# A change to a kernel

A Trainium2 kernel in raw Bass. Each change is traced through the code before it is run; then its result is given, and at the end why.

## The inputs

From the reference program:

~~~python
kernel_name = 'mk_conv_seq_d1_conv_nchw256_db4037'
_drawn_inputs = setup_inputs
def setup_inputs(seed: int = 0):
    np.random.seed(seed)
    _w = jnp.asarray
    def _rec_inputs():
        import jax
        import jax.numpy as jnp
        _gk = jax.random.key(seed)
        x = -7.109e-05 + 0.9999 * jax.random.normal(jax.random.fold_in(_gk, 1), (16, 256, 128, 128), jnp.float32)
        return x
    x = _rec_inputs()
    def _L0_conv_setup():
        import jax, jax.numpy as jnp
        import numpy as np
        EPS = 1e-12
        NUM_CLASSES = 80
        def _l2_normalize(x, axis):
            n = jnp.sqrt(jnp.sum(x * x, axis=axis, keepdims=True))
            return x / jnp.maximum(n, EPS)
        key = jax.random.key(seed)
        k1, k2, k3, k4 = jax.random.split(key, 4)
        B, C, H, W = (16, 256, 128, 128)
        N = NUM_CLASSES
        features = jax.random.normal(k1, (B, C, H, W), dtype=jnp.float32)
        centroids = jax.random.normal(k2, (N, C), dtype=jnp.float32)
        fc_w = jax.random.normal(k3, (C, C, 1, 1), dtype=jnp.float32) * 0.02
        fc_b = jax.random.normal(k4, (C,), dtype=jnp.float32) * 0.01
        return {'features': features, 'centroids': centroids, 'fc_w': fc_w, 'fc_b': fc_b}
    _L0_conv_all = _L0_conv_setup()
    _L0_conv_in = {k: v for k, v in _L0_conv_all.items() if k in ('centroids', 'fc_w', 'fc_b', )}
    del _L0_conv_all
    return {
        "x": x,
        "L0_conv_centroids": _L0_conv_in["centroids"],
        "L0_conv_fc_w": _L0_conv_in["fc_w"],
        "L0_conv_fc_b": _L0_conv_in["fc_b"],
    }
def setup_inputs(seed=0):
    import zlib
    import numpy as np
    out = dict(_drawn_inputs(seed))
    spreads = {}
    factors = {}
    for name, (base, spread) in spreads.items():
        noise = np.random.default_rng([zlib.crc32(name.encode()), seed]).standard_normal(out[name].shape)
        drawn = base * np.exp(spread * noise) if base else spread * noise
        out[name] = jnp.asarray(drawn.astype(out[name].dtype))
    for name, factor in factors.items():
        out[name] = (out[name] * factor).astype(out[name].dtype)
    return out
~~~

## The kernel

This version passes the check below.

~~~python
from contextlib import ExitStack
import concourse.bass as bass
from concourse import mybir
FP32 = mybir.dt.float32
FP32R = mybir.dt.float32r
BF16 = mybir.dt.bfloat16
I32 = mybir.dt.int32
U32 = mybir.dt.uint32
ALU = mybir.AluOpType
ACT = mybir.ActivationFunctionType
AX_X = mybir.AxisListType.X
EPS = 1e-12
def centre_smoothing_conv_kernel(nc, x, centroids, fc_w, fc_b, out):
    B, C, H, W = x.shape
    N = centroids.shape[0]
    O = fc_w.shape[0]
    P = 128
    KC = C // P
    OC = O // P
    PIX = 512
    T = PIX // P
    BLOCKS = H * W // PIX
    U = 4
    GROUPS = BLOCKS // U
    CX = C + 2
    TOTAL = B * BLOCKS
    ROWS = BLOCKS - 1
    GATHER = BLOCKS
    DELTA = BLOCKS + 1
    BLEND = BLOCKS + 2
    CONV = BLOCKS + 3
    STORE = BLOCKS + 4
    RING = BLOCKS + 4
    RING_GROUPS = RING // U
    x_v = x.rearrange("b (k p) h w -> b p k (h w)", p=P)
    out_v = out.rearrange("b (k p) h w -> b p k (h w)", p=P)
    table = nc.dram_tensor("centre_table", [N, C], FP32, kind="Internal").ap()
    ctx = ExitStack()
    with ctx:
        def sb(name, shape, dt=FP32):
            return ctx.enter_context(nc.sbuf_tensor(name, shape, dt))
        def pb(name, shape, dt=FP32):
            return ctx.enter_context(nc.psum_tensor(name, shape, dt))
        def sem(name):
            return ctx.enter_context(nc.semaphore(name))
        image = sb("image", [P, RING, T, C])
        index = sb("index", [P, RING, T], U32)
        stage = sb("stage", [P, 2, KC, PIX])
        x_hi = sb("x_hi", [P, T, CX], FP32R)
        x_lo = sb("x_lo", [P, T, C], FP32R)
        mask = sb("mask", [P, 2, T, N], FP32R)
        order = sb("order", [P, T, N], BF16)
        top = sb("top", [P, T])
        found = sb("found", [P, T, 8], U32)
        rows = sb("rows", [P, U, T], U32)
        blend = sb("blend", [P, U, T, C])
        square = sb("square", [P, T, C], BF16)
        distance = sb("distance", [P, 2, T])
        alpha = sb("alpha", [P, 2, T])
        y_hi = sb("y_hi", [P, KC, PIX], FP32R)
        y_lo = sb("y_lo", [P, KC, PIX], FP32R)
        result = sb("result", [P, 2, OC, PIX])
        centre = sb("centre", [N, C])
        count = sb("count", [N, 2])
        class_t = sb("class_t", [P, KC, N])
        w_hi = sb("w_hi", [P, KC, O], FP32R)
        w_lo = sb("w_lo", [P, KC, O], FP32R)
        bias = sb("bias", [P, OC])
        ident = sb("ident", [P, P])
        norm = sb("norm", [N, 6])
        cent_in = blend[0:N, 0, 0, :]
        cent_sq = blend[0:N, 1, 0, :]
        w_in = blend[:, 2, 0:KC, :]
        order_i = blend[:, 3].rearrange("p t c -> p (t c)")[:, 0:T * N].bitcast(I32)
        xt_ps = pb("xt_ps", [P, T, C])
        yt_ps = pb("yt_ps", [P, KC, PIX])
        conv_ps = pb("conv_ps", [P, OC, PIX])
        sim_bank = pb("sim_bank", [P, PIX])
        sim_ps = sim_bank[:, 0:T * N].rearrange("p (t n) -> p t n", t=T)
        sum_bank = pb("sum_bank", [P, PIX])
        sum_ps = sum_bank[0:N, 0:CX]
        hot = x_hi[:, :, :].rearrange("p t c -> p (t c)")[0:N, 0:PIX]
        parts = x_lo[0:N, 0:2, :]
        pick_ps = (xt_ps[:, 0, :], xt_ps[:, 2, :])
        w_ps = conv_ps[:, 0, :].rearrange("p (k c) -> p k c", k=KC)
        s_const = sem("s_const")
        s_cent = sem("s_cent")
        s_in = sem("s_in")
        s_one = sem("s_one")
        s_setup_act = sem("s_setup_act")
        s_setup_dve = sem("s_setup_dve")
        s_setup_pe = sem("s_setup_pe")
        s_load = [sem(f"s_load{n}") for n in range(U)]
        s_gather = [sem(f"s_gather{n}") for n in range(U)]
        s_store = [sem(f"s_store{n}") for n in range(2)]
        s_table = sem("s_table")
        s_rows = sem("s_rows")
        s_sim = sem("s_sim")
        s_xt = sem("s_xt")
        s_top = sem("s_top")
        s_found = sem("s_found")
        s_mask = sem("s_mask")
        s_index = sem("s_index")
        s_kept = sem("s_kept")
        s_hi = sem("s_hi")
        s_lo = sem("s_lo")
        s_sum = sem("s_sum")
        s_cchain = sem("s_cchain")
        s_centre = sem("s_centre")
        s_delta = sem("s_delta")
        s_dist = sem("s_dist")
        s_alpha = sem("s_alpha")
        s_y = sem("s_y")
        s_yt = sem("s_yt")
        s_y_hi = sem("s_y_hi")
        s_y_lo = sem("s_y_lo")
        s_conv = sem("s_conv")
        s_result = sem("s_result")
        s_part = sem("s_part")
        s_class = sem("s_class")
        s_turned = sem("s_turned")
        s_hot = sem("s_hot")
        s_pick = sem("s_pick")
        block = ctx.enter_context(nc.Block())
        def done(n, each=1):
            return (n + 1) * each
        def landed(n):
            return (n + 1) * 16
        def behind(b, j, u, lag):
            least = lambda v, low: v if isinstance(v, int) else low
            return least(b, 2) * BLOCKS + least(j, 1) * U + u >= lag
        def live(b, j, u, lag):
            if not isinstance(b, int):
                return True
            if isinstance(j, int):
                return 0 <= b * BLOCKS + j * U + u - lag < TOTAL
            if b == 0:
                return lag < U
            return b < B or lag >= BLOCKS
        def schedule(eng, step, end_in_full=False, apart=1, last_apart=False):
            def group(b, j):
                for u in range(U):
                    step(b, j, u)
            def image_steps(b, end=GROUPS):
                for j in range(apart):
                    group(b, j)
                with eng.Fori(apart, end) as j:
                    group(b, j)
            image_steps(0)
            image_steps(1)
            with eng.Fori(2, B - 1 if last_apart else B) as b:
                image_steps(b)
            if last_apart:
                image_steps(B - 1, GROUPS - 1)
                group(B - 1, GROUPS - 1)
            if end_in_full:
                for j in range(GROUPS):
                    group(B, j)
            else:
                image_steps(B)
            group(B, GROUPS)
        def nth(b, j, u):
            return b * BLOCKS + j * U + u
        def alone(b, j, u):
            return live(b, j, u, 0) and not live(b, j, u, CONV)
        def closes(b, j, u):
            return isinstance(j, int) and j == 0 and u == 0 and live(b, j, u, 1)
        def taken(b, j, u):
            return live(b, j, u, 0) and live(b, j, u, CONV + 1)
        def takes(b, j, u):
            last = isinstance(b, int) and b == B - 1 and isinstance(j, int) and j == GROUPS - 1 and u == U - 1
            return live(b, j, u, 0) and live(b, j, u, CONV) and not last
        def first_image(b):
            return isinstance(b, int) and b == 0
        def opens(b, j, u):
            return first_image(b) and isinstance(j, int) and j == 0 and u == 0
        def tail(b, j, u):
            return not live(b, j, u, 0)
        def picks(b, j, u):
            return tail(b, j, u) and live(b, j, u, BLEND) and not (isinstance(j, int) and j == 0 and u < 2)
        def turns(b, j, u):
            return tail(b, j, u) and u == 1 and not (isinstance(j, int) and j == GROUPS)
        def picked(j, u):
            return j * U + u - 1
        def stage_of(b, u):
            if first_image(b) and u >= 2:
                return blend[:, u].rearrange("p t c -> p (t c)").rearrange("p (k n) -> p k n", k=KC)
            return stage[:, u % 2]
        def xt_of(b, j, u):
            if alone(b, j, u) and u % 2:
                return yt_ps[:, :, :].rearrange("p k n -> p (k n)").rearrange("p (t c) -> p t c", t=T)
            return xt_ps[:, :, :]
        def sim_of(b, j, u):
            if alone(b, j, u) and u % 2:
                return conv_ps[:, 1, 0:T * N].rearrange("p (t n) -> p t n", t=T)
            return sim_ps
        def entry(b, j, u):
            return tail(b, j, u) and isinstance(j, int) and j == 0 and u == 0
        def pairs(b, j, u):
            return tail(b, j, u) and live(b, j, u, BLEND) and not entry(b, j, u)
        def alpha_done(b, j, u, half):
            n = nth(b, j, u) - BLEND
            return 2 * n - (TOTAL - DELTA) + half + 1 if pairs(b, j, u) else done(n)
        def before(b, j, u):
            if u:
                return b, j, u - 1
            if isinstance(j, int) and j == 0:
                return (b - 1 if isinstance(b, int) else b), GROUPS - 1, U - 1
            return b, (j - 1 if isinstance(j, int) else j), U - 1
        def ring_group(b, j, ahead=0):
            return (b * GROUPS + j + ahead) % RING_GROUPS
        def blend_place(b, j, u):
            return ring_group(b, j) * U + u + 2 if u < 2 else ring_group(b, j, 1) * U + u - 2
        def delta_place(b, j, u):
            return ring_group(b, j, 1) * U + u - 1 if u else ring_group(b, j) * U + U - 1
        def rows_place(b, j, u):
            return ring_group(b, j, 1) * U + u + 1 if u + 1 < U else ring_group(b, j, 2) * U
        @block.sync
        def _(sp):
            sp.dma_start(cent_in, centroids).then_inc(s_cent, 16)
            def store(b2, j2, u2):
                sp.wait_ge(s_result, done(nth(b2, j2, u2), OC))
                sp.dma_start(out_v[b2, :, :, bass.ds((j2 * U + u2) * PIX, PIX)], result[:, u2 % 2]
                             ).then_inc(s_store[u2 % 2], 16)
            def step(b, j, u):
                i = nth(b, j, u)
                if live(b, j, u, 0) and live(b, j, u, STORE + 2):
                    if isinstance(j, int) and j * U + u < U + 2:
                        store(b - 2, GROUPS - 2 + (j * U + u + 2) // U, (u + 2) % U)
                    else:
                        store(b - 1, j - 2 + (u + 2) // U, (u + 2) % U)
                if live(b, j, u, 0):
                    lag = U if first_image(b) else 2
                    if behind(b, j, u, lag):
                        sp.wait_ge(s_xt, done(i - lag))
                    elif u >= 2:
                        sp.wait_ge(s_const, 5)
                        sp.wait_ge(s_setup_pe, 2)
                    sp.dma_start(stage_of(b, u), x_v[b, :, :, bass.ds((j * U + u) * PIX, PIX)]).then_inc(s_load[u], 16)
                if opens(b, j, u):
                    sp.dma_start(w_in, fc_w.rearrange("(k p) c h w -> p k (c h w)", p=P)).then_inc(s_in, 16)
                    sp.dma_start(bias[:, :], fc_b.rearrange("(k p) -> p k", p=P),
                                 allow_slow_non_contiguous=True).then_inc(s_in, 16)
                if tail(b, j, u) and isinstance(j, int) and j == 0:
                    if u == 0:
                        store(b - 2, GROUPS - 1 - 1, U - 2)
                        store(b - 2, GROUPS - 1 - 1, U - 1)
                    store(b - 2, GROUPS - 1, u)
                elif tail(b, j, u):
                    store(b - 1, j - 1, u)
            schedule(sp, step, apart=2)
            for slot in range(2):
                sp.wait_ge(s_store[slot], landed(TOTAL // 2 - 1))
        @block.gpsimd
        def _(pool):
            nc.gpsimd.memset(ident[:, :], 0.0).then_inc(s_const, 1)
            pool.wait_ge(s_const, 1)
            nc.gpsimd.affine_select(out=ident[:, :], in_=ident[:, :], compare_op=ALU.not_equal, fill=1.0, base=0,
                                    pattern=[[-1, P]], channel_multiplier=1).then_inc(s_const, 1)
            nc.gpsimd.iota(order_i, pattern=[[0, T], [1, N]], base=0, channel_multiplier=0).then_inc(s_const, 1)
            pool.wait_ge(s_const, 3)
            nc.gpsimd.tensor_copy(order[:, :, :].rearrange("p t n -> p (t n)"), order_i).then_inc(s_const, 1)
            nc.gpsimd.memset(x_hi[:, :, C:CX].bitcast(FP32), 1.0).then_inc(s_const, 1)
            def step(b, j, u):
                i = nth(b, j, u)
                n = i - GATHER
                gathers = live(b, j, u, GATHER)
                fresh = isinstance(j, int) and j == 0 and u == 0 and gathers
                ahead = (u + 1) % U
                direct = tail(b, j, u) and not fresh
                if gathers:
                    if direct:
                        pool.wait_ge(s_index, done(n))
                    elif behind(b, j, u, GATHER + 1):
                        pool.wait_ge(s_rows, done(n, 2))
                    if behind(b, j, u, GATHER + U):
                        pool.wait_ge(s_yt, done(n - U, KC))
                    elif u >= 2:
                        pool.wait_ge(s_xt, done(BLOCKS - U + u))
                    if fresh:
                        if behind(b, j, u, GATHER + 1):
                            pool.wait_ge(s_gather[U - 1], landed(T * GROUPS * (b - 1) - 1))
                        pool.wait_ge(s_centre, b)
                if gathers and not behind(b, j, u, GATHER + 1):
                    pool.wait_ge(s_index, 1)
                    nc.gpsimd.tensor_copy(rows[:, 0, :], index[:, 0, :]).then_inc(s_rows, 2)
                    pool.wait_ge(s_rows, 2)
                if gathers and not direct:
                    if behind(b, j, u, ROWS + U):
                        pool.wait_ge(s_gather[ahead], landed(T * ((b * GROUPS + j) - GROUPS + (u + 1) // U) - 1))
                    else:
                        pool.wait_ge(s_index, done(i - ROWS))
                    kept = index[:, bass.ds(rows_place(b, j, u), 1)].rearrange("p a t -> p (a t)")
                    if fresh:
                        nc.gpsimd.tensor_copy(rows[:, ahead, 0:T // 2], kept[:, 0:T // 2]).then_inc(s_rows, 1)
                        pool.wait_ge(s_const, 5)
                        pool.dma_start(table, centre[:, :]).then_inc(s_table, 16)
                        pool.wait_ge(s_table, landed(b - 1))
                        nc.gpsimd.tensor_copy(rows[:, ahead, T // 2:T], kept[:, T // 2:T]).then_inc(s_rows, 1)
                    else:
                        nc.gpsimd.tensor_copy(rows[:, ahead, :], kept).then_inc(s_rows, 2)
                if gathers:
                    pool.wait_ge(s_const, 5)
                    place = index[:, n % RING] if direct else rows[:, u]
                    for t in range(T - 1 if tail(b, j, u) else T):
                        pool.indirect_dma_start(blend[:, u, t, :], None, table,
                                                bass.IndirectOffsetOnAxis(place[:, t:t + 1], 0)
                                                ).then_inc(s_gather[u], 16)
            schedule(pool, step, end_in_full=True)
        @block.scalar
        def _(act):
            act.wait_ge(s_one, 1)
            nc.scalar.activation(norm[:, 5:6], norm[:, 5:6], ACT.Sqrt)
            act.wait_ge(s_cent, 16)
            nc.scalar.activation(cent_sq, cent_in, ACT.Square, accum_out=norm[:, 0:1]).then_inc(s_setup_act, 1)
            act.wait_ge(s_setup_act, 1)
            nc.scalar.activation(norm[:, 1:2], norm[:, 0:1], ACT.Sqrt).then_inc(s_setup_act, 1)
            nc.scalar.activation(norm[:, 4:5], norm[:, 0:1], ACT.Exp, scale=-1.0).then_inc(s_hi, 1)
            act.wait_ge(s_setup_pe, 2)
            nc.scalar.activation(w_hi[:, :, :], w_ps, ACT.Copy).then_inc(s_setup_act, 1)
            def weigh(b, j, u, lag):
                n = nth(b, j, u) - lag
                slot = (u - lag) % U
                act.wait_ge(s_delta, done(n))
                halves = 2 if lag == BLEND else 1
                for half in range(halves):
                    part = slice(half * T // halves, (half + 1) * T // halves)
                    for t in range(part.start, part.stop):
                        nc.scalar.activation(square[:, t], blend[:, slot, t], ACT.Square,
                                             accum_out=distance[:, slot % 2, t:t + 1]).then_inc(s_dist, 1)
                    act.wait_ge(s_dist, done(n, T) - T + part.stop)
                    if half == 0 and behind(b, j, u, lag + 2):
                        act.wait_ge(s_y, done(n - 2))
                    nc.scalar.activation(alpha[:, slot % 2, part], distance[:, slot % 2, part], ACT.Exp,
                                         scale=-1.0 / C).then_inc(s_alpha, 1)
            def keep_index(b, j, u):
                i = nth(b, j, u)
                act.wait_ge(s_found, done(i))
                if behind(b, j, u, RING):
                    act.wait_ge(s_rows, done(i - RING, 2))
                nc.scalar.activation(index[:, bass.ds(ring_group(b, j) * U + u, 1)].rearrange("p a t -> p (a t)"),
                                     found[:, :, 0], ACT.Copy).then_inc(s_index, 1)
            def step(b, j, u):
                i = nth(b, j, u)
                if live(b, j, u, STORE):
                    n = i - STORE
                    if behind(b, j, u, STORE + 2):
                        act.wait_ge(s_store[u % 2], landed((b * GROUPS + j) * 2 + u // 2 - STORE // 2 - 1))
                    for o in range(OC):
                        act.wait_ge(s_conv, done(n, OC) - OC + o + 1)
                        nc.scalar.activation(result[:, u % 2, o], conv_ps[:, o], ACT.Relu,
                                             bias=bias[:, o:o + 1]).then_inc(s_result, 1)
                if closes(b, j, u):
                    act.wait_ge(s_cchain, b * 2)
                    if behind(b, j, u, BLOCKS + 1):
                        act.wait_ge(s_table, landed(b - 2))
                    nc.scalar.activation(centre[:, :], sum_ps[:, 0:C], ACT.Copy, scale=count[:, 1:2]).then_inc(s_centre, 1)
                if live(b, j, u, CONV):
                    n = i - CONV
                    if behind(b, j, u, CONV + 1):
                        act.wait_ge(s_conv, done(n - 1, OC))
                    for k in range(KC):
                        act.wait_ge(s_yt, done(n, KC) - KC + k + 1)
                        nc.scalar.activation(y_hi[:, k], yt_ps[:, k], ACT.Copy).then_inc(s_y_hi, 1)
                if closes(b, j, u) and tail(b, j, u):
                    act.wait_ge(s_centre, b)
                    nc.scalar.activation(parts[:, 0], centre[:, :], ACT.Copy).then_inc(s_part, 1)
                if pairs(b, j, u):
                    weigh(b, j, u, BLEND)
                if turns(b, j, u):
                    act.wait_ge(s_turned, j + 1)
                    if not (isinstance(j, int) and j == 0):
                        act.wait_ge(s_pick, picked(j, u))
                    nc.scalar.activation(hot, sim_bank[0:N, :], ACT.Copy).then_inc(s_hot, 1)
                if taken(b, j, u):
                    keep_index(b, j, u)
                if live(b, j, u, 0):
                    act.wait_ge(s_xt, done(i))
                    if behind(b, j, u, RING):
                        act.wait_ge(s_y, done(i - RING))
                    nc.scalar.activation(image[:, bass.ds(ring_group(b, j) * U + u, 1)].rearrange("p a t c -> p (a t) c"),
                                         xt_of(b, j, u), ACT.Copy).then_inc(s_kept, 1)
                    if behind(b, j, u, 1):
                        act.wait_ge(s_sum, done(i - 1))
                    nc.scalar.activation(x_hi[:, :, 0:C], xt_of(b, j, u), ACT.Copy).then_inc(s_hi, 1)
                    if not taken(b, j, u):
                        keep_index(b, j, u)
                    if live(b, j, u, DELTA):
                        weigh(b, j, u, DELTA)
            schedule(act, step)
        @block.vector
        def _(dve):
            squared, root, r, s = (norm[:, n:n + 1] for n in range(4))
            steps = [0]
            def then(ins):
                steps[0] += 1
                ins.then_inc(s_setup_dve, 1)
                dve.wait_ge(s_setup_dve, steps[0])
            nc.vector.memset(norm[:, 5:6], 1.0).then_inc(s_one, 1)
            dve.wait_ge(s_setup_act, 2)
            then(nc.vector.tensor_scalar(root, root, EPS, None, ALU.max))
            then(nc.vector.reciprocal(r, root))
            then(nc.vector.tensor_tensor(s, squared, r, ALU.mult))
            then(nc.vector.tensor_tensor(s, s, root, ALU.add))
            then(nc.vector.tensor_scalar(s, s, 0.5, EPS, ALU.mult, ALU.max))
            then(nc.vector.reciprocal(r, s))
            then(nc.vector.tensor_scalar(cent_sq, cent_in, r, None, ALU.mult))
            dve.wait_ge(s_setup_pe, 1)
            then(nc.vector.tensor_copy(class_t[:, :, :], sim_ps[:, 0:KC, :]))
            dve.wait_ge(s_const, 5)
            def per_class(v):
                return v.unsqueeze(2).to_broadcast([P, T, N])
            def kept(place):
                return image[:, bass.ds(place, 1)].rearrange("p a t c -> p (a t) c")
            def differences(b, j, u, lag, place):
                slot = (u - lag) % U
                group_of = (b * GROUPS + j) - RING_GROUPS + (u - lag + RING) // U
                dve.wait_ge(s_gather[slot], landed(T * (group_of + 1) - 1))
                dve.wait_ge(s_kept, done(nth(b, j, u) - lag))
                nc.vector.tensor_tensor(blend[:, slot], blend[:, slot], kept(place), ALU.subtract).then_inc(s_delta, 1)
            def picked_differences(b, j, u):
                slot = (u + 2) % U
                place = kept(blend_place(b, j, u))
                dve.wait_ge(s_gather[slot], landed(T * GROUPS * (B - 1) + (T - 1) * (j + (u + 2) // U) - 1))
                nc.vector.tensor_tensor(blend[:, slot, 0:T - 1], blend[:, slot, 0:T - 1], place[:, 0:T - 1], ALU.subtract)
                dve.wait_ge(s_pick, picked(j, u))
                nc.vector.tensor_tensor(blend[:, slot, T - 1], pick_ps[u % 2], place[:, T - 1], ALU.subtract).then_inc(s_delta, 1)
            def rests(b, j, u):
                n = nth(b, j, u) - CONV
                if behind(b, j, u, CONV + 1):
                    dve.wait_ge(s_conv, done(n - 1, OC))
                for k in range(KC):
                    dve.wait_ge(s_y_hi, done(n, KC) - KC + k + 1)
                    nc.vector.tensor_tensor(y_lo[:, k], yt_ps[:, k], y_hi[:, k].bitcast(FP32),
                                            ALU.subtract).then_inc(s_y_lo, 1)
            def maximum(n, tile, copied):
                dve.wait_ge(s_sim, done(n))
                if copied:
                    dve.wait_ge(s_index, done(n - 1))
                nc.vector.reduce_max(top[:, :], tile, AX_X).then_inc(s_top, 1)
            def search(n, tile):
                dve.wait_ge(s_const, 5)
                dve.wait_ge(s_top, done(n))
                for t in range(T):
                    last = nc.vector.max_index(found[:, t, :], top[:, t:t + 1].to_broadcast([P, 8]), tile[:, t, :])
                last.then_inc(s_found, 1)
            def counts(b, j, u):
                dve.wait_ge(s_sum, done(nth(b, j, u) - 1))
                nc.vector.tensor_scalar(count[:, 0:1], sum_ps[:, C:C + 1], 1.0, None, ALU.max).then_inc(s_cchain, 1)
                dve.wait_ge(s_cchain, b * 2 - 1)
                nc.vector.reciprocal(count[:, 1:2], count[:, 0:1]).then_inc(s_cchain, 1)
            def step(b, j, u):
                i = nth(b, j, u)
                if live(b, j, u, 1):
                    dve.wait_ge(s_hi, done(i))
                    if behind(b, j, u, 2):
                        dve.wait_ge(s_sum, done(i - 2))
                    nc.vector.tensor_tensor(x_lo[:, :, :], xt_of(*before(b, j, u)), x_hi[:, :, 0:C].bitcast(FP32),
                                            ALU.subtract).then_inc(s_lo, 1)
                if pairs(b, j, u):
                    if picks(b, j, u):
                        picked_differences(b, j, u)
                    else:
                        differences(b, j, u, BLEND, blend_place(b, j, u))
                if live(b, j, u, CONV) and tail(b, j, u) and not entry(b, j, u):
                    rests(b, j, u)
                if closes(b, j, u) and not live(b, j, u, BLEND):
                    counts(b, j, u)
                if live(b, j, u, 0):
                    if not taken(b, j, u):
                        maximum(i, sim_of(b, j, u), behind(b, j, u, 1))
                        search(i, sim_of(b, j, u))
                    dve.wait_ge(s_found, done(i))
                    if behind(b, j, u, 2):
                        dve.wait_ge(s_sum, done(i - 2))
                    nc.vector.tensor_tensor(mask[:, u % 2], order[:, :, :], per_class(found[:, :, 0]), ALU.is_equal).then_inc(s_mask, 1)
                if opens(b, j, u):
                    dve.wait_ge(s_setup_act, 3)
                    then(nc.vector.tensor_tensor(w_lo[:, :, :], w_ps, w_hi[:, :, :].bitcast(FP32), ALU.subtract))
                if live(b, j, u, BLEND):
                    slot = (u + 2) % U
                    dve.wait_ge(s_alpha, alpha_done(b, j, u, 0))
                    place = kept(blend_place(b, j, u))
                    for t in range(T):
                        if t == T // 2 and pairs(b, j, u):
                            dve.wait_ge(s_alpha, alpha_done(b, j, u, 1))
                        if t == T // 2 and closes(b, j, u):
                            counts(b, j, u)
                        last = nc.vector.scalar_tensor_tensor(blend[:, slot, t], blend[:, slot, t], alpha[:, u % 2, t:t + 1],
                                                              place[:, t], ALU.mult, ALU.add)
                    last.then_inc(s_y, 1)
                if live(b, j, u, CONV) and (live(b, j, u, 0) or entry(b, j, u)):
                    rests(b, j, u)
                late = isinstance(j, int) and j == 0 and u == 1
                if takes(b, j, u):
                    maximum(i + 1, sim_ps, True)
                    if late:
                        search(i + 1, sim_ps)
                if live(b, j, u, 0) and live(b, j, u, DELTA):
                    differences(b, j, u, DELTA, delta_place(b, j, u))
                if takes(b, j, u) and not late:
                    search(i + 1, sim_ps)
                if closes(b, j, u) and tail(b, j, u):
                    dve.wait_ge(s_part, 1)
                    nc.vector.tensor_tensor(parts[:, 1], centre[:, :], parts[:, 0].bitcast(FP32), ALU.subtract).then_inc(s_part, 1)
                if u == 0 and turns(b, j, 1):
                    if not (isinstance(j, int) and j == 0):
                        dve.wait_ge(s_turned, j)
                    four = index[:, bass.ds(ring_group(b - 1, j) * U, U), T - 1:T].rearrange("p a t -> p (a t)")
                    nc.vector.tensor_tensor(mask[:, 0], order[:, :, :], per_class(four), ALU.is_equal).then_inc(s_class, 1)
            schedule(dve, step, last_apart=True)
        @block.tensor
        def _(pe):
            pe.wait_ge(s_const, 2)
            for n in range(8):
                nc.tensor.matmul(yt_ps[:, 0, 0:P], ident[:, :], ident[:, :], start=True, stop=True)
            pe.wait_ge(s_const, 5)
            pe.wait_ge(s_setup_dve, 7)
            for k in range(KC):
                last = nc.tensor.transpose(sim_ps[:, k, :], cent_sq[:, k * P:(k + 1) * P], ident[0:N, 0:N])
            last.then_inc(s_setup_pe, 1)
            pe.wait_ge(s_setup_dve, 8)
            def add_to_sums(u, first, t, part):
                return nc.tensor.matmul(sum_ps if part is x_hi else sum_ps[:, 0:C], mask[:, (u + 1) % 2, t, :], part[:, t, :],
                                        start=(first and t == 0 and part is x_hi), stop=False, skip_group_check=True)
            def before_sums(b, j, u):
                i = nth(b, j, u)
                first = isinstance(j, int) and j == 0 and u == 1
                if first and behind(b, j, u, BLOCKS):
                    pe.wait_ge(s_centre, b)
                pe.wait_ge(s_mask, done(i - 1))
                pe.wait_ge(s_lo, done(i - 1))
                return first
            def sums(b, j, u):
                if live(b, j, u, 1):
                    first = before_sums(b, j, u)
                    for t in range(T):
                        for part in (x_hi, x_lo):
                            last = add_to_sums(u, first, t, part)
                    last.then_inc(s_sum, 1)
            def similarity(tile, place, t, k):
                return nc.tensor.matmul(tile[:, t, :], place[:, k, t * P:(t + 1) * P], class_t[:, k, :],
                                        start=(k == 0), stop=(k == KC - 1))
            def pick(b, j, u):
                pe.wait_ge(s_part, 2)
                pe.wait_ge(s_hot, j + (u + 2) // U)
                if isinstance(j, int) and j == 0:
                    pe.wait_ge(s_lo, TOTAL)
                else:
                    pe.wait_ge(s_delta, done(nth(b, j, u) - BLEND - 2))
                place = (u + 2) % U
                for h in range(2):
                    last = nc.tensor.matmul(pick_ps[u % 2], hot[:, place * P:(place + 1) * P], parts[:, h],
                                            start=(h == 0), stop=(h == 1))
                last.then_inc(s_pick, 1)
            def turn(j):
                pe.wait_ge(s_class, j + 1)
                if isinstance(j, int) and j == 0:
                    pe.wait_ge(s_found, TOTAL)
                else:
                    pe.wait_ge(s_hot, j)
                for q in range(U):
                    last = nc.tensor.transpose(sim_bank[0:N, q * P:(q + 1) * P], mask[:, 0, q, :].bitcast(FP32), ident[:, :])
                last.then_inc(s_turned, 1)
            def step(b, j, u):
                i = nth(b, j, u)
                if picks(b, j, u):
                    pick(b, j, u)
                if turns(b, j, u):
                    turn(j)
                if live(b, j, u, CONV):
                    n = i - CONV
                    pe.wait_ge(s_y, done(n))
                    if behind(b, j, u, CONV + 1):
                        pe.wait_ge(s_y_lo, done(n - 1, KC))
                    else:
                        pe.wait_ge(s_lo, done(i - 2))
                    for k in range(KC):
                        for t in range(T):
                            last = nc.tensor.transpose(yt_ps[:, k, t * P:(t + 1) * P], blend[:, (u + 1) % U, t, k * P:(k + 1) * P],
                                                       ident[:, :])
                        last.then_inc(s_yt, 1)
                if closes(b, j, u) and not alone(b, j, u):
                    sums(b, j, u)
                if live(b, j, u, 0) and not taken(b, j, u):
                    pe.wait_ge(s_load[u], landed(b * GROUPS + j))
                    lag = 2 if alone(b, j, u) else 1
                    if behind(b, j, u, lag):
                        pe.wait_ge(s_found, done(i - lag))
                    for t in range(T):
                        for k in range(KC):
                            last = similarity(sim_of(b, j, u), stage_of(b, u), t, k)
                    last.then_inc(s_sim, 1)
                if opens(b, j, u):
                    pe.wait_ge(s_in, 32)
                    for k in range(KC):
                        for o in range(OC):
                            last = nc.tensor.transpose(w_ps[:, k, o * P:(o + 1) * P], w_in[:, o, k * P:(k + 1) * P], ident[:, :])
                    last.then_inc(s_setup_pe, 1)
                if live(b, j, u, 0):
                    lag = 2 if alone(b, j, u) else 1
                    if behind(b, j, u, lag):
                        pe.wait_ge(s_lo, done(i - lag))
                    for t in range(T):
                        for k in range(KC):
                            last = nc.tensor.transpose(xt_of(b, j, u)[:, t, k * P:(k + 1) * P], stage_of(b, u)[:, k, t * P:(t + 1) * P],
                                                       ident[:, :])
                    last.then_inc(s_xt, 1)
                turned = takes(b, j, u) and not closes(b, j, u)
                if not turned and not (closes(b, j, u) and not alone(b, j, u)):
                    sums(b, j, u)
                if takes(b, j, u):
                    if turned:
                        first = before_sums(b, j, u)
                    pe.wait_ge(s_load[(u + 1) % U], landed(b * GROUPS + j + (u + 1) // U))
                    pe.wait_ge(s_found, done(i))
                    for t in range(T):
                        for k, part in enumerate((x_hi, x_lo)):
                            if turned:
                                added = add_to_sums(u, first, t, part)
                                if t == T - 1 and k == KC - 1:
                                    added.then_inc(s_sum, 1)
                            last = similarity(sim_ps, stage_of(b, (u + 1) % U), t, k)
                    last.then_inc(s_sim, 1)
                if live(b, j, u, CONV):
                    n = i - CONV
                    if behind(b, j, u, CONV + 1):
                        pe.wait_ge(s_result, done(n - 1, OC))
                    else:
                        pe.wait_ge(s_setup_act, 3)
                        pe.wait_ge(s_setup_dve, 9)
                    for k in range(KC):
                        pe.wait_ge(s_y_hi, done(n, KC) - KC + k + 1)
                        for o in range(OC):
                            for w in (w_hi, w_lo):
                                nc.tensor.matmul(conv_ps[:, o], w[:, k, o * P:(o + 1) * P], y_hi[:, k],
                                                 start=(k == 0 and w is w_hi), stop=False)
                    for k in range(KC):
                        pe.wait_ge(s_y_lo, done(n, KC) - KC + k + 1)
                        for o in range(OC):
                            last = nc.tensor.matmul(conv_ps[:, o], w_hi[:, k, o * P:(o + 1) * P], y_lo[:, k],
                                                    start=False, stop=(k == KC - 1))
                            if k == KC - 1:
                                last.then_inc(s_conv, 1)
            schedule(pe, step, last_apart=True)
_INS = ["x", "L0_conv_centroids", "L0_conv_fc_w", "L0_conv_fc_b"]
def kernel(**inputs):
    import numpy as _np
    import concourse.bacc as _bacc
    from concourse import mybir as _mybir
    from concourse.bass_utils import run_bass_kernel_spmd as _run
    nc = _bacc.Bacc("TRN2", target_bir_lowering=False, num_devices=1)
    arrays, args = {}, []
    for name in _INS:
        a = _np.ascontiguousarray(inputs[name])
        arrays[f"in_{name}_dram"] = a
        args.append(nc.dram_tensor(f"in_{name}_dram", a.shape, _mybir.dt.from_np(a.dtype), kind="ExternalInput").ap())
    shape = inputs["x"].shape
    out_shape = (shape[0], inputs["L0_conv_fc_w"].shape[0], shape[2], shape[3])
    args.append(nc.dram_tensor("out_0_dram", out_shape, _mybir.dt.float32, kind="ExternalOutput").ap())
    centre_smoothing_conv_kernel(nc, *args)
    r = _run(nc, [arrays], core_ids=[0])
    return r.results[0]["out_0_dram"]
~~~

## The check

Each version is built for the chip and then run in the instruction-level simulator with its race detector on. The run must end, and the outputs must be finite and agree with the reference within bounds. A version can fail by a data race, a semaphore race, a deadlock, NaN or inf, wrong values, a read of memory that it has not written, or a refusal by the build. The simulator fills memory that was never written with NaN and refuses most reads of bytes that still belong to an earlier tile.

## Change 1, to the kernel above

~~~diff
--- before.py
+++ after.py
@@ -197,10 +197,12 @@
         def entry(b, j, u):
             return tail(b, j, u) and isinstance(j, int) and j == 0 and u == 0
         def pairs(b, j, u):
-            return tail(b, j, u) and live(b, j, u, BLEND) and not entry(b, j, u)
+            return live(b, j, u, BLEND) and (tail(b, j, u) and not entry(b, j, u) or first_of(b, j, u, 2))
+        def first_of(b, j, u, n):
+            return live(b, j, u, 0) and isinstance(j, int) and j == 0 and u == n
         def alpha_done(b, j, u, half):
             n = nth(b, j, u) - BLEND
-            return 2 * n - (TOTAL - DELTA) + half + 1 if pairs(b, j, u) else done(n)
+            return 2 * n - (TOTAL - DELTA) + half + 1 if tail(b, j, u) and pairs(b, j, u) else done(n)
         def before(b, j, u):
             if u:
                 return b, j, u - 1
@@ -224,11 +226,6 @@
                              ).then_inc(s_store[u2 % 2], 16)
             def step(b, j, u):
                 i = nth(b, j, u)
-                if live(b, j, u, 0) and live(b, j, u, STORE + 2):
-                    if isinstance(j, int) and j * U + u < U + 2:
-                        store(b - 2, GROUPS - 2 + (j * U + u + 2) // U, (u + 2) % U)
-                    else:
-                        store(b - 1, j - 2 + (u + 2) // U, (u + 2) % U)
                 if live(b, j, u, 0):
                     lag = U if first_image(b) else 2
                     if behind(b, j, u, lag):
@@ -241,6 +238,11 @@
                     sp.dma_start(w_in, fc_w.rearrange("(k p) c h w -> p k (c h w)", p=P)).then_inc(s_in, 16)
                     sp.dma_start(bias[:, :], fc_b.rearrange("(k p) -> p k", p=P),
                                  allow_slow_non_contiguous=True).then_inc(s_in, 16)
+                if live(b, j, u, 0) and live(b, j, u, STORE + 2):
+                    if isinstance(j, int) and j * U + u < U + 2:
+                        store(b - 2, GROUPS - 2 + (j * U + u + 2) // U, (u + 2) % U)
+                    else:
+                        store(b - 1, j - 2 + (u + 2) // U, (u + 2) % U)
                 if tail(b, j, u) and isinstance(j, int) and j == 0:
                     if u == 0:
                         store(b - 2, GROUPS - 1 - 1, U - 2)
@@ -322,7 +324,7 @@
                 n = nth(b, j, u) - lag
                 slot = (u - lag) % U
                 act.wait_ge(s_delta, done(n))
-                halves = 2 if lag == BLEND else 1
+                halves = 2 if tail(b, j, u) else 1
                 for half in range(halves):
                     part = slice(half * T // halves, (half + 1) * T // halves)
                     for t in range(part.start, part.stop):
@@ -385,7 +387,7 @@
                     nc.scalar.activation(x_hi[:, :, 0:C], xt_of(b, j, u), ACT.Copy).then_inc(s_hi, 1)
                     if not taken(b, j, u):
                         keep_index(b, j, u)
-                    if live(b, j, u, DELTA):
+                    if live(b, j, u, DELTA) and not first_of(b, j, u, 1):
                         weigh(b, j, u, DELTA)
             schedule(act, step)
         @block.vector
@@ -425,6 +427,11 @@
                 nc.vector.tensor_tensor(blend[:, slot, 0:T - 1], blend[:, slot, 0:T - 1], place[:, 0:T - 1], ALU.subtract)
                 dve.wait_ge(s_pick, picked(j, u))
                 nc.vector.tensor_tensor(blend[:, slot, T - 1], pick_ps[u % 2], place[:, T - 1], ALU.subtract).then_inc(s_delta, 1)
+            def image_rests(n, tile):
+                dve.wait_ge(s_hi, done(n + 1))
+                if not isinstance(n, int) or n >= 1:
+                    dve.wait_ge(s_sum, done(n - 1))
+                nc.vector.tensor_tensor(x_lo[:, :, :], tile, x_hi[:, :, 0:C].bitcast(FP32), ALU.subtract).then_inc(s_lo, 1)
             def rests(b, j, u):
                 n = nth(b, j, u) - CONV
                 if behind(b, j, u, CONV + 1):
@@ -444,6 +451,8 @@
                 for t in range(T):
                     last = nc.vector.max_index(found[:, t, :], top[:, t:t + 1].to_broadcast([P, 8]), tile[:, t, :])
                 last.then_inc(s_found, 1)
+            def late(b, j, u):
+                return pairs(b, j, u) or tail(b, j, u) and not entry(b, j, u)
             def counts(b, j, u):
                 dve.wait_ge(s_sum, done(nth(b, j, u) - 1))
                 nc.vector.tensor_scalar(count[:, 0:1], sum_ps[:, C:C + 1], 1.0, None, ALU.max).then_inc(s_cchain, 1)
@@ -451,25 +460,33 @@
                 nc.vector.reciprocal(count[:, 1:2], count[:, 0:1]).then_inc(s_cchain, 1)
             def step(b, j, u):
                 i = nth(b, j, u)
-                if live(b, j, u, 1):
-                    dve.wait_ge(s_hi, done(i))
-                    if behind(b, j, u, 2):
-                        dve.wait_ge(s_sum, done(i - 2))
-                    nc.vector.tensor_tensor(x_lo[:, :, :], xt_of(*before(b, j, u)), x_hi[:, :, 0:C].bitcast(FP32),
-                                            ALU.subtract).then_inc(s_lo, 1)
+                if live(b, j, u, 1) and not taken(b, j, u):
+                    image_rests(i - 1, xt_of(*before(b, j, u)))
                 if pairs(b, j, u):
                     if picks(b, j, u):
                         picked_differences(b, j, u)
                     else:
                         differences(b, j, u, BLEND, blend_place(b, j, u))
-                if live(b, j, u, CONV) and tail(b, j, u) and not entry(b, j, u):
+                if live(b, j, u, CONV) and late(b, j, u):
                     rests(b, j, u)
                 if closes(b, j, u) and not live(b, j, u, BLEND):
                     counts(b, j, u)
+                if live(b, j, u, 0) and not taken(b, j, u):
+                    maximum(i, sim_of(b, j, u), behind(b, j, u, 1))
+                    search(i, sim_of(b, j, u))
+                if live(b, j, u, BLEND):
+                    slot = (u + 2) % U
+                    dve.wait_ge(s_alpha, alpha_done(b, j, u, 0))
+                    place = kept(blend_place(b, j, u))
+                    for t in range(T):
+                        if t == T // 2 and tail(b, j, u) and pairs(b, j, u):
+                            dve.wait_ge(s_alpha, alpha_done(b, j, u, 1))
+                        if t == T // 2 and closes(b, j, u):
+                            counts(b, j, u)
+                        last = nc.vector.scalar_tensor_tensor(blend[:, slot, t], blend[:, slot, t], alpha[:, u % 2, t:t + 1],
+                                                              place[:, t], ALU.mult, ALU.add)
+                    last.then_inc(s_y, 1)
                 if live(b, j, u, 0):
-                    if not taken(b, j, u):
-                        maximum(i, sim_of(b, j, u), behind(b, j, u, 1))
-                        search(i, sim_of(b, j, u))
                     dve.wait_ge(s_found, done(i))
                     if behind(b, j, u, 2):
                         dve.wait_ge(s_sum, done(i - 2))
@@ -477,28 +494,14 @@
                 if opens(b, j, u):
                     dve.wait_ge(s_setup_act, 3)
                     then(nc.vector.tensor_tensor(w_lo[:, :, :], w_ps, w_hi[:, :, :].bitcast(FP32), ALU.subtract))
-                if live(b, j, u, BLEND):
-                    slot = (u + 2) % U
-                    dve.wait_ge(s_alpha, alpha_done(b, j, u, 0))
-                    place = kept(blend_place(b, j, u))
-                    for t in range(T):
-                        if t == T // 2 and pairs(b, j, u):
-                            dve.wait_ge(s_alpha, alpha_done(b, j, u, 1))
-                        if t == T // 2 and closes(b, j, u):
-                            counts(b, j, u)
-                        last = nc.vector.scalar_tensor_tensor(blend[:, slot, t], blend[:, slot, t], alpha[:, u % 2, t:t + 1],
-                                                              place[:, t], ALU.mult, ALU.add)
-                    last.then_inc(s_y, 1)
-                if live(b, j, u, CONV) and (live(b, j, u, 0) or entry(b, j, u)):
+                if live(b, j, u, CONV) and not late(b, j, u):
                     rests(b, j, u)
-                late = isinstance(j, int) and j == 0 and u == 1
                 if takes(b, j, u):
                     maximum(i + 1, sim_ps, True)
-                    if late:
-                        search(i + 1, sim_ps)
-                if live(b, j, u, 0) and live(b, j, u, DELTA):
+                if live(b, j, u, 0) and live(b, j, u, DELTA) and not first_of(b, j, u, 1):
                     differences(b, j, u, DELTA, delta_place(b, j, u))
-                if takes(b, j, u) and not late:
+                if takes(b, j, u):
+                    image_rests(i, xt_of(b, j, u))
                     search(i + 1, sim_ps)
                 if closes(b, j, u) and tail(b, j, u):
                     dve.wait_ge(s_part, 1)
~~~

### Trace

Step 1. The hunks in order.
- `pairs` gains live steps with j=0, u=2; `first_of` is new; `alpha_done` keeps its half counting for the tail only.
- SP: the result store moves behind the x load (`stage`, `s_load`, `s_store`).
- ACT `weigh`: `halves` now depends on `tail`. The DELTA weigh is skipped at j=0, u=1.
- DVE: `image_rests` is new (`x_lo`, `xt_ps`, `s_hi`, `s_sum`, `s_lo`), and so is a function `late`.
- DVE `step`: the `x_lo` write moves; `rests` uses `late`; the blend moves in front of the mask; DELTA differences are skipped at j=0, u=1; the special early search goes.

Constants: BLOCKS=32, DELTA=33, BLEND=34, CONV=35, STORE=36, TOTAL=512, RING=36.

Step 2. Is each block's `x_lo` still written exactly once, in order? `taken` holds for i=36..511 and `takes` for i=35..510. Steps 1..35 run `image_rests(i - 1, ...)`, giving blocks 0..34. Steps 35..510 run `image_rests(i, ...)`, giving 35..510. Step 511 is taken and not takes, so it writes nothing. Step 512 is live at lag 1 and not taken, so it writes 511. Step 35 runs both, 34 then 35. `s_lo` ends at 512, which `pe.wait_ge(s_lo, TOTAL)` needs. The source also fits: block 34 is even, so `xt_of` gives `xt_ps`; block 33 is odd and alone, giving `yt_ps`.

Step 3. Waits of `image_rests(n)`: `s_hi` must reach n+2. Setup's Exp adds one to `s_hi`, so n+2 means that x_hi(n) is written. `s_sum` must reach n, so sums(n-1) has read the old `x_lo`. Both values equal the removed waits with i=n+1. When n is an expression the sum wait is always present, and there n is at least 3.

Step 4. Can the earlier `x_lo` cause a cycle? On step 100, DVE waits for x_hi(100). ACT needs xt(100) and `s_sum` 100. PE step 100 transposes after `s_lo` 100 (x_lo(99), from DVE step 99), then adds sums(99), wanting mask(99), x_lo(99) and `s_found` 101. search(100) ran in DVE step 99. ACT's earlier waits on step 100 include conv(64), yt(65) and found(100), supplied by step 99 or by PE's start of step 100. Its weigh comes after x_hi and wants differences(67), which DVE issues before `image_rests`. Nothing loops.

Step 5. The first takes step, 35. DVE runs x_lo(34), maximum and search(35), blend(1), mask(35), rests(0), maximum(36), differences(2), x_lo(35), search(36). maximum(36) wants `s_index` 36, and ACT copies that after x_hi(35), which wants sums(34). PE's turned group for it needs found(35) and lo(34), both issued earlier. PE's y transposes overwrite `yt_ps` after `s_lo` 34, hence after x_lo(33) left that bank.

Step 6. Are PSUM banks shared safely? `image_rests(i)` reads `xt_ps` after `s_hi`, which follows both ACT reads of it. PE's xt(i+1) waits `s_lo` i+1. search(i+1) reads `sim_bank` until `s_found`, and PE's similarity(i+2) waits for that. The PSUM page wants engines kept apart by bank, and these waits do it.

Step 7. The skipped differences. At i=33, u=1 DELTA would be n=0, slot 0; at i=34, u=2 BLEND is n=0, slot (2-34)%4=0. Gather group: (8+0)-9+(2-34+36)//4=0, so `s_gather[0]` 64, the same as the u=1 form. Places: `delta_place` u=1 gives ring group +1, entry 0; `blend_place` u=2 gives the same. DVE and ACT skip the same n and restore it one step later, before n=1. `s_delta` stays one per block.

Step 8. ACT at u=2, step 66: `weigh(..., BLEND)` for n=32 wants `s_delta` 33. DVE issues it first in step 66; it needs the pool's gathers of step 64, which need `s_centre` 2 from ACT step 64. The alpha wait `s_y` done(30) is from DVE step 64. Then rests(31) waits for y_hi(31), which ACT copies before weighing, and blend(32) waits `s_alpha` 33. All are in forward order.

Step 9. Alpha counting. Live weighs have `halves` 1, so blocks 0..478 give 479 = TOTAL-DELTA. For the live pair `alpha_done` returns n+1. Tail n=479 wants 2·479-479+1=480, then 481. These match. `distance` and `alpha` slots alternate between n=32 and 33, and each weigh waits on `s_dist` before its Exp, so `square` is not rewritten in flight.

Step 10. Blend ahead of mask, with counts inside. At i=64, `counts` waits `s_sum` 64. PE's closing sums(63) want mask(63) and x_lo(63), both from DVE step 63, so mask(64) is not needed. At 512, x_lo(511) is issued at the step's start, waiting `s_sum` 511, which PE supplies in step 511 through `sums`. Step 32 still uses the separate `counts`.

Step 11. Is the table rewrite still behind all gathers? At pool step 64: block 28 by `s_yt`, 29 by `s_gather[ahead]`, 31 by `s_gather[U - 1]`. Block 30 is covered through `s_centre`: counts sits inside blend(30), after alpha(30) and its gather wait. That position is retained, and blocks 32 onward are gathered only after the rewrite.

Step 12. Same-engine DVE hazards, since the vector page says the drain does not protect a read after write. Blend reads differences only after `s_alpha`, which follows `s_delta`. search waits `s_top`, mask waits `s_found`, and the reciprocal waits `s_cchain`. `found` is read by mask(i) before search(i+1) writes it, and ACT's copy is covered by the `s_index` wait in maximum. `x_lo` writes are separated by `s_sum`, `y_lo` writes by `s_conv`.

Step 13. Image ring: ACT overwrites slot i%36 after `s_y` done(i-36). The delayed differences precede their own `s_y`. Blend slot 0 is gathered anew for n+4 only after `s_yt` of n.

Step 14. SP order. Load(i) waits xt(i-2), then store(i-38) is issued. ACT needs that store landed on step i. xt(i-2) needs only ACT up to step i-3, so no cycle forms. The same store set runs, up to 473 by step 511, and the tail opens with 474. `result` reuse still waits `s_store`, so each parity has one store in flight.

Step 15. Names: the local `late` is gone, so the function is not shadowed; `first_of` is resolved at call time. `late` at entry is false, so rests runs in the second place, once. At i=34 rests is not live in either place. Operands have their former shapes and memories.

Step 16. No fault was found. The riskiest access is the early `x_lo` write in `image_rests`, closed by `dve.wait_ge(s_sum, done(n - 1))` and the `s_hi` wait. Next is the delayed differences at u=2, closed by the matching ACT weigh. The forecast is a pass, with some doubt left for a cross-engine cycle at image borders.

Verdict before the run: it passes the check (chance of passing: 90 in 100).

### Result

The version failed with a data race.

~~~text
RaceCondition: Single-core race (core 0)
WRITE(result) without proper synchronization with prior op READ(result) that updates s_store0 to 32, but this WRITE only waited on s_store0 >= 16. The prior op is SDMA packets on HWDGE queue of SP (qSPDynamicHW) engines 0,1,2,3,4,5,6,7,8,9,10,11,12,13,14,15 (#46 on engine 0).
Prior Instruction I-168 :  SP DMACopy out=[dt.float32@out_0_dram_set:R[SP_tmp_166][[16384, 128], [2097152, 2], [1, 512]], R64[SP_bcreg1_lo:SP_bcreg1_hi]] in=[dt.float32@result_set:[[2048, 128], [512, 2], [1, 512]], R64[SP_bcreg1_lo:SP_bcreg1_hi]] queue=qSPDynamicHW mode=Copy oob_is_err=True cce_op=AluOpType.bypass single_packet=False ant_dge_precooked=True  update:S[s_store0]+=16
Current Instruction I-1799 : ACT Activation wait:S[s_conv]>=R[Activation_tmp_1796] out=[dt.float32@result_set:[[2048, 128], [1, 512]]] in=[dt.float32@conv_ps_set:[[1024, 128], [1, 512]], dt.float32@bias_set:[[2, 128], [1, 1]], 1, 0] func=ActivationFunctionType.Relu  update:S[s_result]++1
~~~

## Trying a fix

The message: ACT's Relu write of `result` reaches the race check knowing only `s_store0` >= 16, while the store that reads that half raises it to 32. The guard `behind(b, j, u, STORE + 2)` asks for 38, but `least` makes it 32+4+u in image 1's j loop. So u=0 and u=1 emit no store wait for any j. Block 4, step 40, is likely the reported write: step 38 waited for 16, block 2's store gives 32. Formerly `store` preceded load 40 in SP's ring, so its read came before the load's write, and similarity(40) waits for that load before conv(4). The SP hunk put the store behind the load and broke this cover. Step 14 wrongly held that `result` reuse still waits `s_store`. A repair can supply the wait in every live step; lowering the guard to `STORE` does so and keeps the new SP order.

~~~diff
--- before.py
+++ after.py
@@ -347,5 +347,5 @@
                 if live(b, j, u, STORE):
                     n = i - STORE
-                    if behind(b, j, u, STORE + 2):
+                    if behind(b, j, u, STORE):
                         act.wait_ge(s_store[u % 2], landed((b * GROUPS + j) * 2 + u // 2 - STORE // 2 - 1))
                     for o in range(OC):
~~~

Step 40 now waits for `s_store[0]` 32, so block 2's store has landed. At steps 36 and 37 the count is landed(-1) = 0, which holds at once; the later store's increment follows `s_result` and hence the wait. Store(i-38) needs only ACT step i-2 and the load's wait on xt(i-2), so no cycle is expected. Other `behind` lags stop at 36 and are exact enough. What remains is a fault elsewhere in the moved DVE work that this race hid. Chance of passing: 86 in 100.

The patched version passed the check.

The pass confirms that image 1's missing store waits were the fault and that no second one lay behind it in this check; the patched version was not run on a chip. The patch cures it: steps 40 and 41 onward wait for the landed store. It keeps the whole change, and the waits it adds at steps 36 and 37 are empty. Queuing `store` before the load again would also mend it, but undoes the SP hunk.

## Why change 1 failed

The deciding rule comes from the Trainium skill's DMA page: on one engine's queue, a completed later descriptor proves that earlier reads there are finished. That protected `result` while SP queued the store in front of the load; behind it, that load's completion says nothing of the store's read, and conv(4) waits for no later load, so Relu needs the store's own semaphore.

A chip could be harmed: Relu can overwrite `result` while the store still reads it (not run on a chip).

The trace in hindsight. Step 14 went wrong: "`result` reuse still waits `s_store`, so each parity has one store in flight". The guard was taken as true for every needed step and never evaluated with a symbolic j. In image 1's loop that left blocks 4, 5, 8, 9 and so on up to 24 and 25 without a wait, although each of them reuses `result`.

Apart from that claim, step 14 examined the moved SP block only for cycles and for the set of stores. It did not ask what the old queue order guaranteed. PE's `pe.wait_ge(s_load[(u + 1) % U], ...)` ahead of conv, together with the store formerly queued before that load, showed the implied protection in the printed code.

The recounts in steps 2, 7 and 9 hold. The pass forecast in step 16 falls with step 14. The patched version makes step 14's sentence true by lowering the guard to `STORE`.

To carry over. When a change reorders two DMAs on one issuing queue, list every buffer reuse that relied on the later one's completion to prove the earlier one's read finished. Evaluate wait guards such as `behind` with the loop variable's minimum, for each u.
